# A change to a kernel

A Trainium2 kernel in raw Bass. Each change is traced through the code before it is run; then its result is given, and at the end why.

## The inputs

From the reference program:

~~~python
kernel_name = 'mk_conv_preact_d2_conv_nhwc128_f325e6'
~~~

The reference program's inputs, by name, type and shape:

~~~text
x: float32 [8, 32, 128, 128]
L0_conv_weight_real: float32 [32, 32, 128, 65]
L0_conv_weight_imag: float32 [32, 32, 128, 65]
L1_conv_norm1_w: float32 [1]
L1_conv_norm1_b: float32 [1]
L1_conv_Kcw: float32 [1, 32, 32, 17, 2]
L1_conv_Ksw: float32 [32, 1]
L1_conv_Qcw: float32 [1, 32, 32, 17, 2]
L1_conv_Qsw: float32 [32, 1]
L1_conv_Vcw: float32 [1, 32, 32, 17, 2]
L1_conv_Vsw: float32 [32, 1]
L1_conv_Pcw: float32 [32, 1, 64, 33, 2]
L1_conv_Psw: float32 [1, 32]
L1_conv_attn_w: float32 [1]
L1_conv_attn_b: float32 [1]
L1_conv_norm2_w: float32 [1]
L1_conv_norm2_b: float32 [1]
L1_conv_m0cw: float32 [1, 1, 64, 33, 2]
L1_conv_m0sw: float32 [1, 1]
L1_conv_m1cw: float32 [1, 1, 64, 33, 2]
L1_conv_m1sw: float32 [1, 1]
L1_conv_mon_w: float32 [1]
L1_conv_mon_b: float32 [1]
~~~

## The kernel

This version passes the check below. Parts that the changes do not touch are left out, as marked.

~~~python
from contextlib import ExitStack
import numpy as np
import concourse.bass as bass
from concourse import mybir
F32 = mybir.dt.float32
ALU = mybir.AluOpType
ACT = mybir.ActivationFunctionType
AX = mybir.AxisListType
B, T, N = 8, 32, 128
NH = 32
P = 128
NIMG = B * T
NF = N // 2 + 1
ND = 2 * NF
MF = 33
HM = 64
JT = 9
CH = B
CW = CH * N
GRP = 4
PERGRP = float(T * N * GRP)
PIX = N * N
EPS = 1e-5
LOW = list(range(16)) + list(range(-16, 0))
HIGH = list(range(16, 32)) + list(range(-32, -16))
KQ = 16
# ... lines 27 to 32 stand in the diff
        a = np.ascontiguousarray(a, dtype=np.float32).reshape(P, -1)
        where[name] = (at, a.shape[1])
        at += a.shape[1]
        cols.append(a)
    return np.concatenate(cols, axis=1), where
def shape_constants():
    y = np.arange(N)
    th = 2 * np.pi * np.outer(y, ROW_HF) / N
# ... lines 41 to 59 left out
    herm, turn = np.zeros((P, P)), np.zeros((P, P))
# ... lines 61 to 69 left out
    cov0 = np.where(ROW_HF == 0, 0.0, 1.0)[:, None] * np.ones((1, P))
    energy0 = cov0 * np.where(ROW_HF == -32, 0.5, 1.0)[:, None]
    wt = np.full((P, MF), 128.0)
    wt[:, 0] = 64.0
    wt[:64, :17] = 0.0
# ... lines 75 to 83 stand in the diff
    m0 = np.where((wj == 0) | (wj == 64), 1.0, 2.0)[:, None]
    k0 = np.concatenate([m0 * np.cos(tj0.T), (-m0 * np.sin(tj0.T))[1:64]], 0)
    grp = (np.arange(N)[:, None] // GRP == np.arange(N)[None, :] // GRP) / PERGRP
# ... lines 87 to 93 stand in the diff
        ("herm", herm), ("herm_y", herm_y), ("turn", turn), ("cov0", cov0), ("energy0", energy0),
        ("twos", np.full((P, P), 2.0)), ("mask", np.tile(np.eye(KQ), (P // KQ, 1))),
        ("is_re", 1.0 - ROW_C), ("is_im", 1.0 * ROW_C), ("neg_im", -1.0 * ROW_C),
        ("im_dc", (ROW_HF == 0) * 1.0 * ROW_C), ("not_im_dc", 1.0 - (ROW_HF == 0) * ROW_C),
    ])
def lay_weights(d):
    rows = np.array([(LOW + HIGH).index(h) for h in ROW_HF])
    low_rows = np.array([LOW.index(h) for h in ROW_HF[:64]])
# ... lines 102 to 118 left out
    for c, name in ((0, "r"), (1, "i")):
# ... lines 120 to 125 left out
        groups["vp"] += [("v_" + name, by_row(v)), ("vrev_" + name, mirrored(v[:, :, 0])[:, rows].T),
# ... lines 127 to 129 left out
    for name in ("Qsw", "Ksw", "Vsw", "Psw"):
        groups["small"].append((name, np.broadcast_to(d["L1_conv_" + name].reshape(1, NH), (P, NH))))
    for name in ("norm1_w", "norm1_b", "attn_w", "attn_b", "norm2_w", "norm2_b", "m0sw", "m1sw", "mon_w", "mon_b"):
        groups["small"].append((name, np.broadcast_to(d["L1_conv_" + name].reshape(1, 1), (P, 1))))
# ... lines 134 to 140 stand in the diff
    return START.get((s[0] if isinstance(s, list) else s).name, 0)
def at(s, u):
    return s[u] if isinstance(s, list) else s
def now(s, i, u, by=1):
    return at(s, u), (by * (i + 1) if isinstance(s, list) else by * (2 * i + u + 1)) + begins(s)
def prev(s, i, u, by=1):
    assert begins(s) > 0 or (u and not isinstance(s, list))
    return (s[1 - u], by * (i + u) + begins(s)) if isinstance(s, list) else (s, by * (2 * i + u) + begins(s))
def prev2(s, i, u, by=1):
    assert begins(s) > 0
    return s[u], by * i + begins(s)
def done(s, steps, by=1):
    return by * steps + begins(s)
def build(nc, x, w_all, consts, cat, weights, wat, out):
# ... lines 155 to 160 left out
    xs_d = nc.dram_tensor("xs_d", (N, 2, T, B, NF), F32).ap()
# ... lines 162 to 164 left out
    def sem(name, n=None, starts=0):
        if n is not None:
            return [sem(f"{name}{i}", None, starts) for i in range(n)]
        s = nc.alloc_semaphore(name)
        in_stage.append(s)
        if starts:
            START[s.name] = starts
            pending.append(s)
        return s
    def pool_dma_sem(name):
        return [nc.alloc_semaphore(f"{name}{u}") for u in range(2)]
    def free_all(eng):
        for s in pending:
            eng.sem_inc(s, START[s.name])
# ... lines 179 to 188 left out
    def laid_channel(t, c):
        return t[bass.ds(c, 1), :, :].rearrange("o y n -> y (o n)")
    def channel_of(t, c):
        return t[:, bass.ds(c, 1), :, :].rearrange("b o y w -> y (b o) w")
    with whole:
# ... lines 194 to 196 left out
        def K(name, lo=0, hi=P):
            a, n = cat[name]
            return cst[lo:hi, a:a + n]
        ps = [whole.enter_context(nc.psum_tensor(f"bank{i}", [P, 512], F32)) for i in range(8)]
        gn_scale = keep("gn_scale", B)
        gn_shift = keep("gn_shift", B)
        def linker(eng, link):
            count = [0]
            def run(ins):
                count[0] += 1
                ins.then_inc(link, 1)
                eng.wait_ge(link, count[0])
# ... lines 209 to 214 left out
            link(nc.vector.tensor_tensor(tmp, tmp, v, ALU.mult))
            link(nc.vector.tensor_scalar(tmp, tmp, -0.5, 1.5, ALU.mult, ALU.add))
            link(nc.vector.tensor_tensor(r, r, tmp, ALU.mult))
# ... lines 218 to 273 stand in the diff
                    link(nc.vector.tensor_tensor(tmp[:, :], mean, mean, ALU.mult))
                    link(nc.vector.tensor_tensor(var, var, tmp[:, :], ALU.subtract))
                    inv_std(dve, link, var, gn_scale[:, :], tmp[:, :], var_ready, root_ready, 1)
                    link(nc.vector.tensor_tensor(gn_shift[:, :], mean, gn_scale[:, :], ALU.mult))
# ... lines 278 to 291 stand in the diff
        end_stage()
        with ExitStack() as st:
# ... lines 294 to 405 stand in the diff
                    turn(T // 2 - 1, True)
        end_stage()
        with ExitStack() as st:
            def sb(name, cols):
                return st.enter_context(nc.sbuf_tensor(name, [P, cols], F32))
            GJ = 13
            GROUPS = NF // GJ
            SLOTS = 4
            STEPS = N // 8
# ... lines 415 to 423 left out
            x_in = sem("s2_x_in", 2)
            stored, res_free = pool_dma_sem("s2_stored"), sem("s2_res_free", 2, 1)
# ... lines 426 to 429 left out
            with nc.Block() as block:
                @block.sync
                def _(sp):
                    def load_x(n, u):
                        for f in range(2):
                            sp.dma_start(rv[u][64 * f:64 * f + 64, :, :, :].rearrange("p q b j -> p q (b j)"),
                                         xs_d[bass.ds(8 * n + 4 * f, SLOTS), :, :, :, :].rearrange("s c t b j -> (c t) s (b j)")
                                         ).then_inc(x_in[u], 16)
                    def load_w(n):
                        for g in range(GROUPS):
                            sp.wait_ge(group_ps[g], n + begins(group_ps))
                            lo = g * GJ * SLOTS * T
                            sp.dma_start(wt[:, lo:lo + GJ * SLOTS * T],
                                         w_all[bass.ds(n, 1), g, :, :].rearrange("k p n -> (k p) n")).then_inc(w_in[g], 16)
# ... lines 444 to 448 left out
                    with sp.Fori(1, STEPS // 2) as i:
                        for u in range(2):
                            for done in (made_act, made_dve):
                                sp.wait_ge(done[GROUPS - 1], 2 * i + u - 1)
# ... lines 453 to 455 left out
                def _(pool):
                    free_all(pool)
                    nc.gpsimd.memset(mov[:, :], 0.0).then_inc(cleared, 1)
                    with pool.Fori(0, STEPS // 2) as i:
                        for u in range(2):
                            for g in range(GROUPS):
                                pool.wait_ge(copied[g], 2 * i + u + 1 + begins(copied))
                            for f in range(2):
                                pool.dma_start(ds_d[bass.ds(16 * i + 8 * u + 4 * f, 4), :, :, :].rearrange("s o b n -> (s o) (b n)"),
                                               res[u][:, f * B * ND:(f + 1) * B * ND]).then_inc(stored[u], 16)
                            pool.wait_ge(*now(stored, i, u, 32))
# ... lines 467 to 529 left out
        with ExitStack() as st:
            def sb(name, cols):
                return st.enter_context(nc.sbuf_tensor(name, [P, cols], F32))
            gn2_scale, gn2_shift = keep("gn2_scale", B * 32), keep("gn2_shift", B * 32)
            xin = [sb(f"s3_x{u}", CW) for u in range(2)]
# ... lines 535 to 538 left out
            sq, zero = sb("s3_sq", CW), sb("s3_zero", 1)
            zero_ready = sem("s3_zero_ready")
            acc, acq = sb("s3_sum", CW), sb("s3_sumsq", CW)
            grp, tmp = sb("s3_grp", 512), sb("s3_tmp", 256)
            x_in, d_in, negated, stored = sem("s3_x_in", 2), sem("s3_d_in", 2), sem("s3_negated", 2), sem("s3_stored", 2, 16)
            col_ps, col_sb, row_ps, added = ([sem(f"s3_{n}{h}_", 2, 1) for h in range(2)] for n in ("col_ps", "col_sb", "row_ps", "added"))
            squared, summed, sqsummed = (sem("s3_" + n, None, 1) for n in ("squared", "summed", "sqsummed"))
            zeroed, tot_ps, lk, var_ready, root_ready = (sem("s3_" + n) for n in ("zeroed", "tot_ps", "link", "var_ready", "root_ready"))
            with nc.Block() as block:
                @block.sync
                def _(sp):
                    def load_spectrum(i, u):
                        sp.wait_ge(*prev2(col_ps[1], i, u))
                        sp.dma_start(sp_in[u][:, :], ds_d[:, bass.ds(2 * i + u, 1), :, :].rearrange("s o b n -> s (o b n)")
                                     ).then_inc(d_in[u], 16)
                    def turn(i, last):
                        for u in range(2):
# ... lines 556 to 562 stand in the diff
                    turn(T // 2 - 1, True)
                @block.gpsimd
                def _(pool):
                    def negate(i, u):
                        pool.wait_ge(*now(d_in, i, u, 16))
                        pool.wait_ge(*prev2(col_ps[1], i, u))
# ... lines 569 to 581 left out
                def _(pe):
                    def cols(i, u):
# ... lines 584 to 587 left out
                        for h in range(2):
                            pe.wait_ge(*prev2(col_sb[h], i, u))
# ... lines 590 to 593 left out
                            last.then_inc(col_ps[h][u], 1)
                    def turn(i, last_turn):
                        for u in range(2):
                            if not (last_turn and u):
                                cols(i + u, 1 - u)
                            for h in range(2):
                                pe.wait_ge(*now(col_sb[h], i, u))
# ... lines 601 to 604 left out
                                last.then_inc(row_ps[h][u], 1)
# ... lines 606 to 609 left out
                    for h in range(2):
                        pe.wait_ge(added[h][0], done(added[h], T // 2))
                        pe.wait_ge(added[h][1], done(added[h], T // 2))
                    pe.wait_ge(summed, done(summed, T))
                    pe.wait_ge(sqsummed, done(sqsummed, T))
                    for k in range(2):
                        nc.tensor.matmul(ps[4 + k][:, :], K("ones"), acc[:, k * 512:(k + 1) * 512], start=True, stop=True)
                        last = nc.tensor.matmul(ps[6 + k][:, :], K("ones"), acq[:, k * 512:(k + 1) * 512], start=True, stop=True)
                    last.then_inc(tot_ps, 1)
                @block.scalar
                def _(act):
                    def halves(i, u):
                        for h in range(2):
                            act.wait_ge(*now(col_ps[h], i, u))
                            act.wait_ge(*prev2(row_ps[h], i, u))
                            nc.scalar.copy(half[u][h][:, :], ps[2 * u + h][:, :]).then_inc(col_sb[h][u], 1)
                    def turn(i, last):
                        for u in range(2):
                            if not (last and u):
                                halves(i + u, 1 - u)
                            for h in range(2):
                                act.wait_ge(*now(added[h], i, u))
                            act.dma_start(laid_channel(x1_d, 2 * i + u), x1[u][:, :]).then_inc(stored[u], 16)
                            act.wait_ge(*prev(sqsummed, i, u))
                            nc.scalar.activation(sq[:, :], x1[u][:, :], ACT.Square).then_inc(squared, 1)
# ... lines 635 to 688 left out
        turned = ExitStack()
# ... lines 690 to 701 left out
        def forward_cols(pe, i, u, h, rf, row_sb, col_ps, col_free):
            pe.wait_ge(*now(row_sb[h], i, u))
            pe.wait_ge(*prev(col_free[h], i, u))
            for k in range(4):
                o = ps[4 + h][:, k * 2 * MF:(k + 1) * 2 * MF]
                for part, name in ((0, "ga"), (1, "gb")):
                    for q in range(4):
                        rows = slice(32 * q, 32 * q + 32)
# ... lines 710 to 712 left out
        def copy_rows(eng, copy, scale, i, u, h, rf, row_ps, row_sb, col_ps):
# ... lines 714 to 716 left out
            turned = four[:, :, N:2 * N].rearrange("w n (g c k) -> w n g c k", g=4, c=2)
# ... lines 718 to 721 left out
        with ExitStack() as st:
            def sb(name, cols):
                return st.enter_context(nc.sbuf_tensor(name, [P, cols], F32))
            xin = [sb(f"s4_x{u}", CW) for u in range(2)]
            g = [sb(f"s4_g{u}", CW) for u in range(2)]
            sq = sb("s4_sq", CW)
            rf = [sb(f"s4_rowft{u}", CH * 2 * N)[:, :].rearrange("w (n r) -> w n r", n=CH) for u in range(2)]
            x_in, scaled, stored = sem("s4_x_in", 2), sem("s4_scaled", 2, 1), sem("s4_stored", 2, 16)
            g_ready, squared, reduced = sem("s4_g_ready"), sem("s4_squared", 2, 1), sem("s4_reduced", None, 1)
            row_ps, col_ps = ([sem(f"s4_{n}{h}_", 2, s) for h in range(2)] for n, s in (("row_ps", 1), ("col_ps", 1)))
            row_sb = sem("s4_row_sb", 2, 1)
            col_sb = sem("s4_col_sb", 2, 1)
            small_in = sem("s4_small_in")
            with nc.Block() as block:
# ... lines 736 to 760 left out
                def _(pe):
                    def rows(i, u):
# ... lines 763 to 765 left out
                    def turn(i, last):
                        for u in range(2):
                            if not (last and u):
                                rows(i + u, 1 - u)
                            for h in range(2):
                                forward_cols(pe, i, u, h, rf[u], row_sb, col_ps, col_sb)
# ... lines 772 to 781 left out
                def _(act):
                    def store(i, u):
                        act.wait_ge(*now(g_ready, i, u))
                        act.dma_start(channel_of(g_d, 2 * i + u), g[u][:, :]).then_inc(stored[u], 16)
                    def rows(i, u):
# ... lines 787 to 790 left out
                    def turn(i, last):
                        for u in range(2):
                            if not (last and u):
                                store(i + u, 1 - u)
                                rows(i + u, 1 - u)
                                square(i + u, 1 - u)
                            copy_cols(act, nc.scalar.copy, i, u, 0)
# ... lines 798 to 806 left out
                def _(dve):
                    def rows(i, u):
                        copy_rows(dve, nc.vector.tensor_copy, nc.vector.tensor_scalar_mul, i, u, 1, rf[u], row_ps, row_sb, col_ps)
                    def turn(i, last):
                        for u in range(2):
                            dve.wait_ge(*now(squared, i, u))
                            nc.vector.tensor_reduce(per_image(img_sumsq[:, :], i, u), sq[:, :].rearrange("y (n w) -> y n w", n=CH), AX.X,
                                                    ALU.add).then_inc(reduced, 1)
                            if not (last and u):
                                rows(i + u, 1 - u)
                            copy_cols(dve, nc.vector.tensor_copy, i, u, 1)
# ... lines 818 to 822 left out
        with ExitStack() as st:
            def sb(name, cols):
                return st.enter_context(nc.sbuf_tensor(name, [P, cols], F32))
# ... lines 826 to 852 left out
            with nc.Block() as block:
# ... lines 854 to 860 left out
                    nc.tensor.matmul(ps[0][:, 0:NIMG], K("ones"), img_sum[:, :], start=True, stop=True)
                    nc.tensor.matmul(ps[0][:, NIMG:2 * NIMG], K("ones"), img_sumsq[:, :], start=True, stop=True)
# ... lines 863 to 896 left out
                def _(act):
# ... lines 898 to 907 left out
                    with act.Fori(0, TU) as i:
                        for u in range(2):
                            act.wait_ge(*prev2(prod_ready, i, u))
                            for j in range(JT):
                                last = nc.scalar.activation(part[u][:, j * NIMG:(j + 1) * NIMG], LU3[:, j, :], ACT.Copy,
                                                            scale=g_r[:, bass.ds((2 * i + u) * JT + j, 1)])
# ... lines 914 to 1046 left out
                        link(nc.vector.scalar_tensor_tensor(m, m, r[:, NIMG + gb:NIMG + gb + 1], K("ident"), ALU.mult, ALU.add))
# ... lines 1048 to 1050 left out
            def sb(name, cols):
                return st.enter_context(nc.sbuf_tensor(name, [P, cols], F32))
# ... lines 1053 to 1149 left out
                        nc.tensor.matmul(ps[7][:, g * P:(g + 1) * P], flat[g][:, :], K("ident"), start=True, stop=True).then_inc(turned_ps[g], 1)
# ... lines 1151 to 1231 left out
            def sb(name, cols):
                return st.enter_context(nc.sbuf_tensor(name, [P, cols], F32))
# ... lines 1234 to 1290 left out
            def sb(name, cols):
                return st.enter_context(nc.sbuf_tensor(name, [P, cols], F32))
# ... lines 1293 to 1319 left out
                    def transpose(i, u):
                        pe.wait_ge(*now(g_in, i, u, 16))
                        pe.wait_ge(*prev2(t_sb, i, u))
                        for g in range(2):
                            last = nc.tensor.matmul(ps[u][:, g * P:(g + 1) * P], gs[u][:, g * P:(g + 1) * P], K("ident"),
                                                    start=True, stop=True)
                        last.then_inc(t_ps[u], 1)
# ... lines 1327 to 1333 left out
                    def turn(i, u):
                        pe.wait_ge(*now(y_sb, i, u))
                        pe.wait_ge(*prev2(c_sb, i, u))
                        nc.tensor.matmul(ps[4 + u][:, 0:NIMG], K("turn"), ys[u][:, :], start=True, stop=True).then_inc(j_ps[u], 1)
# ... lines 1338 to 1360 left out
                        last = nc.tensor.matmul(ps[7][0:1, NIMG + g * P:NIMG + (g + 1) * P], mix_const[:, g:g + 1], K("ident"),
                                                start=True, stop=True)
# ... lines 1363 to 1453 left out
            def sb(name, cols):
                return st.enter_context(nc.sbuf_tensor(name, [P, cols], F32))
# ... lines 1456 to 1489 left out
                    def turn(i, last):
                        for u in range(2):
                            if not (last and u):
                                rows(i + u, 1 - u)
                            for h in range(2):
                                inverse_cols(pe, i, u, h, half[u][h], half_sb, ps[4 + 2 * u + h], prev2(taken[h], i, u), out_ps)
# ... lines 1496 to 1504 left out
                    def turn(i, last):
                        for u in range(2):
                            if not (last and u):
                                halves(i + u, 1 - u)
                            act.wait_ge(*now(y_ready, i, u, 2))
                            act.dma_start(laid_channel(y_d, 2 * i + u), y[u][:, :]).then_inc(stored[u], 16)
                            act.wait_ge(*prev(reduced, i, u))
                            nc.scalar.activation(sq[:, :], y[u][:, :], ACT.Square).then_inc(squared, 1)
# ... lines 1513 to 1549 left out
        with ExitStack() as st:
            def sb(name, cols):
                return st.enter_context(nc.sbuf_tensor("s10_" + name, [P, cols], F32))
# ... lines 1553 to 1556 left out
            sq = sb("sq", CW)
# ... lines 1558 to 1566 left out
            row_ps, col_ps = ([lsem(f"{n}{h}_", 2, s) for h in range(2)] for n, s in (("row_ps", 0), ("col_ps", 1)))
# ... lines 1568 to 1573 left out
            squared, reduced, zeroed = lsem("squared"), lsem("reduced", None, 1), lsem("zeroed")
            m_stored = lsem("m_stored", 2, 16)
            tot_ps, var_ready, root_ready, lk = (lsem(n) for n in ("tot_ps", "var_ready", "root_ready", "link"))
            MR, MI = SM("m1_r"), SM("m1_i")
            with nc.Block() as block:
# ... lines 1579 to 1626 left out
                def _(pe):
                    nc.tensor.matmul(ps[0][:, 0:NIMG], K("ones"), img_sum[:, :], start=True, stop=True)
                    nc.tensor.matmul(ps[0][:, NIMG:2 * NIMG], K("ones"), img_sumsq[:, :], start=True, stop=True).then_inc(tot_ps, 1)
# ... lines 1630 to 1636 left out
                    def rows(i, u):
# ... lines 1638 to 1640 left out
                    def cols(i, u):
                        for h in range(2):
                            forward_cols(pe, i, u, h, rf[u], row_sb, col_ps, spec_done)
                    def turn(i, last):
                        for u in range(2):
                            more = not (last and u)
                            if more:
                                inv_rows(i + u, 1 - u)
                            rows(i, u)
                            if more:
                                inv_cols(i + u, 1 - u)
                            cols(i, u)
# ... lines 1653 to 1673 left out
                    def turn(i, last):
                        for u in range(2):
                            more = not (last and u)
                            if more:
                                halves(i + u, 1 - u)
                            copy_rows(act, nc.scalar.copy, nc.scalar.mul, i, u, 1, rf[u], row_ps, row_sb, col_ps)
                            if more:
                                gelu(i + u, 1 - u)
                            act.wait_ge(*prev(reduced, i, u))
                            nc.scalar.activation(sq[:, :], v[u][:, :], ACT.Square).then_inc(squared, 1)
# ... lines 1684 to 1769 left out
        with ExitStack() as st:
            def sb(name, cols):
                return st.enter_context(nc.sbuf_tensor("s11_" + name, [P, cols], F32))
# ... lines 1773 to 1783 left out
            stored, finished = lsem("stored", 2, 16), lsem("finished", 2, 1)
# ... lines 1785 to 1787 left out
            herm_ps, herm_sb, tot_ps, var_ready, root_ready, lk, zeroed, const_ready = (
# ... lines 1789 to 1791 left out
            with nc.Block() as block:
# ... lines 1793 to 1827 left out
                def _(pe):
                    nc.tensor.matmul(ps[2][:, 0:NIMG], K("herm"), conv1_3[:, :, 0], start=True, stop=True).then_inc(herm_ps, 1)
                    nc.tensor.matmul(ps[0][:, 0:NIMG], K("ones"), img_sum[:, :], start=True, stop=True)
                    nc.tensor.matmul(ps[0][:, NIMG:2 * NIMG], K("ones"), img_sumsq[:, :], start=True, stop=True)
# ... lines 1832 to 1836 left out
                    def rows(i, u):
# ... lines 1838 to 1840 left out
                    def turn(i, last):
                        for u in range(2):
                            if not (last and u):
                                rows(i + u, 1 - u)
                            for h in range(2):
                                inverse_cols(pe, i, u, h, half[u][h], half_sb, ps[4 + 2 * u + h], prev2(taken[h], i, u), out_ps)
# ... lines 1847 to 1851 left out
                def _(act):
# ... lines 1853 to 1860 left out
                    def scale_y(i, u):
                        act.wait_ge(*now(t_in["y"], i, u, 16))
                        for n in range(CH):
                            w = slice(n * N, (n + 1) * N)
                            last = nc.scalar.activation(tin["y"][u][:, w], tin["y"][u][:, w], ACT.Copy,
                                                        scale=a_scale[:, bass.ds(2 * i + u + T * n, 1)])
                        last.then_inc(y_scaled[u], 1)
                    def turn(i, last):
                        for u in range(2):
                            if not (last and u):
                                halves(i + u, 1 - u)
                                scale_y(i + u, 1 - u)
                            act.wait_ge(*now(finished, i, u))
                            act.dma_start(laid_channel(out, 2 * i + u), res[u][:, :]).then_inc(stored[u], 16)
# ... lines 1875 to 1879 left out
                    for u in range(2):
                        act.wait_ge(stored[u], done(stored, NT, 16))
                @block.vector
                def _(dve):
                    tt, ts, stt = nc.vector.tensor_tensor, nc.vector.tensor_scalar, nc.vector.scalar_tensor_tensor
                    link = linker(dve, lk)
                    dve.wait_ge(tot_ps, 1)
# ... lines 1887 to 1908 left out
                    dve.sem_inc(const_ready, 1)
                    with dve.Fori(0, NT) as i:
                        for u in range(2):
                            dve.wait_ge(*now(x_added, i, u))
                            dve.wait_ge(*prev2(stored, i, u, 16))
# ... lines 1914 to 1920 left out
                            for n in range(CH):
                                w = slice(n * N, (n + 1) * N)
                                c = bass.ds(2 * i + u + T * n, 1)
                                last_m = stt(res[u][:, w], tin["m"][u][:, w], m_scale[:, c], res[u][:, w], ALU.mult, ALU.add)
                            last_m.then_inc(finished[u], 1)
def kernel(**inputs):
    import concourse.bacc as _bacc
    from concourse.bass_utils import run_bass_kernel_spmd as _run
    nc = _bacc.Bacc("TRN2", target_bir_lowering=False, num_devices=1)
# ... lines 1930 to 1936 stand in the diff
    ap = {k: nc.dram_tensor(k, a.shape, F32, kind="ExternalInput").ap() for k, a in arrays.items()}
    out = nc.dram_tensor("out_0", (T, N, CW), F32, kind="ExternalOutput").ap()
    build(nc, ap["in_x"], ap["in_w"], ap["in_consts"], cat, ap["in_weights"], wat, out)
    r = _run(nc, [arrays], core_ids=[0])
    return np.ascontiguousarray(r.results[0]["out_0"].reshape(T, N, B, N).transpose(2, 0, 1, 3))
~~~

## The check

Each version is built for the chip and then run in the instruction-level simulator with its race detector on. The run must end, and the outputs must be finite and agree with the reference within bounds. A version can fail by a data race, a semaphore race, a deadlock, NaN or inf, wrong values, a read of memory that it has not written, or a refusal by the build. The simulator fills memory that was never written with NaN and refuses most reads of bytes that still belong to an earlier tile.

## Change 1, to the kernel above

~~~diff
--- before.py
+++ after.py
@@ -27,6 +27,7 @@
 QUARTERS = [(LOW + HIGH)[KQ * g:KQ * g + KQ] for g in range(4)]
 ROW_HF = np.array([QUARTERS[g][k] for g in range(4) for c in range(2) for k in range(KQ)])
 ROW_C = np.array([c for g in range(4) for c in range(2) for k in range(KQ)])
+SPEC_KY = np.array(list(range(64)) + [64] + [-k for k in range(1, 64)])
 def pack(parts):
     at, cols, where = 0, [], {}
     for name, a in parts:
@@ -75,9 +76,9 @@
     wt[(ROW_HF == -32) & (ROW_C == 1), 0] = 0.0
     lw = np.full((P, JT), 128.0)
     lw[:64, 0] = 64.0
-    hf = (np.arange(N) + 64) % N
-    t0 = 2 * np.pi * np.outer(y, hf) / N
-    g1 = np.concatenate([np.cos(t0), -np.sin(t0)], 1) / N
+    t0 = 2 * np.pi * np.outer(y, SPEC_KY) / N
+    up = 2 * np.pi * np.outer(y, np.arange(64)) / N
+    g1 = np.concatenate([np.cos(up), np.cos(np.pi * y)[:, None], -np.sin(up)[:, 1:]], 1) / N
     wj = 64 - np.arange(NF)
     tj0 = 2 * np.pi * np.outer(y, wj) / N
     ar, ai = np.cos(tj0) / N, -np.sin(tj0) / N
@@ -87,7 +88,7 @@
     return pack([
         ("f1", f1), ("ga", np.concatenate([fr, -fi], 1)), ("gb", np.concatenate([fi, fr], 1)),
         ("inv_re", inv_re), ("inv_im", inv_im), ("inv_w", inv_w), ("sym", sym), ("wt", wt), ("lw", lw),
-        ("g1", g1), ("g2a", np.concatenate([ar, ai], 1)), ("g2b", np.concatenate([-ai, ar], 1)),
+        ("g1", g1), ("g2", np.concatenate([ar, ai], 1)), ("above0", (np.arange(P) % 64 > 0) * 1.0),
         ("cos0", np.cos(t0.T)), ("sin0", np.sin(t0.T)), ("k0", k0), ("grp", grp),
         ("ones", np.ones((P, P))), ("ident", np.eye(P)),
         ("batch", (np.arange(P)[:, None] // (P // B) == np.arange(B)[None, :]) * 1.0),
@@ -134,7 +135,8 @@
     parts = groups["small"] + groups["qk"] + groups["vp"]
     return pack(parts)
 def lay_mixer(w_re, w_im):
-    w = np.stack([np.asarray(w_re), np.asarray(w_im)], 0).reshape(2, T, T, 16, 2, 4, 5, 13)
+    rows = (SPEC_KY + 64) % N
+    w = np.stack([np.asarray(w_re)[:, :, rows], np.asarray(w_im)[:, :, rows]], 0).reshape(2, T, T, 16, 2, 4, 5, 13)
     return np.ascontiguousarray(w.transpose(3, 6, 4, 0, 1, 7, 5, 2)).reshape(16, 5, P, 13 * 4 * T)
 START = {}
 def begins(s):
@@ -218,56 +220,52 @@
         with ExitStack() as st:
             def sb(name, cols):
                 return st.enter_context(nc.sbuf_tensor(name, [P, cols], F32))
-            SW = 2 * CW
-            STEPS = 2 * PIX // SW
-            xin = [sb(f"s0_x{u}", SW) for u in range(2)]
-            sq = [sb(f"s0_q{u}", SW) for u in range(2)]
-            acc, acq = sb("s0_sum", SW), sb("s0_sumsq", SW)
-            x_flat = x.rearrange("b (q t) y w -> (b q) (t y w)", t=2)
+            xin = [sb(f"s0_x{u}", CW) for u in range(4)]
+            sq = [sb(f"s0_q{u}", CW) for u in range(2)]
+            tot = sb("s0_tot", 512)
             cols, grp, tmp = sb("s0_cols", 16), sb("s0_grp", 16), sb("s0_tmp", 8)
-            const_in, zeroed, col_ps = sem("const_in"), sem("s0_zeroed"), sem("s0_col_ps")
-            x_in = sem("s0_x_in", 2)
-            squared, summed, sqsummed = (sem("s0_" + n, 2, 1) for n in ("squared", "summed", "sqsummed"))
+            const_in, col_ps, tot_ps, tot_sb = sem("const_in"), sem("s0_col_ps"), sem("s0_tot_ps"), sem("s0_tot_sb")
+            x_in, summed = sem("s0_x_in", 4), sem("s0_summed", 4, 1)
+            sq_act, sq_dve = sem("s0_sq_act", 4), sem("s0_sq_dve", 4)
             lk, col_sb, grp_ps, var_ready, root_ready = (
                 sem("s0_" + n) for n in ("link", "col_sb", "grp_ps", "var_ready", "root_ready"))
             with nc.Block() as block:
                 @block.sync
                 def _(sp):
+                    for n in range(4):
+                        sp.dma_start(xin[n][:, :], x[n, :, :]).then_inc(x_in[n], 16)
                     sp.dma_start(cst[:, :], consts).then_inc(const_in, 16)
-                    with sp.Fori(0, STEPS // 2) as i:
-                        for u in range(2):
-                            sp.wait_ge(*prev2(summed, i, u))
-                            sp.wait_ge(*prev2(squared, i, u))
-                            sp.dma_start(xin[u][:, :], x_flat[:, bass.ds((2 * i + u) * SW, SW)]).then_inc(x_in[u], 16)
+                    with sp.Fori(1, T // 4) as i:
+                        for n in range(4):
+                            sp.wait_ge(summed[n], i + begins(summed))
+                            sp.dma_start(xin[n][:, :], x[bass.ds(4 * i + n, 1), :, :].rearrange("o y n -> y (o n)")).then_inc(x_in[n], 16)
                 @block.gpsimd
                 def _(pool):
                     free_all(pool)
                 @block.scalar
                 def _(act):
-                    with act.Fori(0, STEPS // 2) as i:
-                        for u in range(2):
-                            act.wait_ge(*now(x_in, i, u, 16))
-                            act.wait_ge(*prev2(sqsummed, i, u))
-                            nc.scalar.activation(sq[u][:, :], xin[u][:, :], ACT.Square).then_inc(squared[u], 1)
+                    with act.Fori(0, T // 4) as i:
+                        for n in range(4):
+                            act.wait_ge(x_in[n], 16 * (i + 1))
+                            act.wait_ge(summed[(n + 2) % 4], i + n // 2 - 1 + begins(summed))
+                            nc.scalar.activation(sq[n % 2][:, 0:512], xin[n][:, 0:512], ACT.Square).then_inc(sq_act[n], 1)
                     act.wait_ge(var_ready, 1)
                     nc.scalar.activation(gn_scale[:, :], grp[:, 8:16], ACT.Sqrt).then_inc(root_ready, 1)
                 @block.vector
                 def _(dve):
-                    nc.vector.memset(acc[:, :], 0.0).then_inc(zeroed, 1)
-                    nc.vector.memset(acq[:, :], 0.0).then_inc(zeroed, 1)
-                    dve.wait_ge(zeroed, 2)
-                    with dve.Fori(0, STEPS // 2) as i:
-                        for u in range(2):
-                            dve.wait_ge(*now(x_in, i, u, 16))
-                            dve.wait_ge(*prev(summed, i, u))
-                            nc.vector.tensor_tensor(acc[:, :], acc[:, :], xin[u][:, :], ALU.add).then_inc(summed[u], 1)
-                            dve.wait_ge(*now(squared, i, u))
-                            dve.wait_ge(*prev(sqsummed, i, u))
-                            nc.vector.tensor_tensor(acq[:, :], acq[:, :], sq[u][:, :], ALU.add).then_inc(sqsummed[u], 1)
+                    with dve.Fori(0, T // 4) as i:
+                        for n in range(4):
+                            dve.wait_ge(x_in[n], 16 * (i + 1))
+                            dve.wait_ge(summed[(n + 2) % 4], i + n // 2 - 1 + begins(summed))
+                            nc.vector.tensor_tensor(sq[n % 2][:, 512:1024], xin[n][:, 512:1024], xin[n][:, 512:1024], ALU.mult
+                                                    ).then_inc(sq_dve[n], 1)
                     link = linker(dve, lk)
+                    dve.wait_ge(tot_ps, 1)
+                    nc.vector.tensor_copy(tot[:, :], ps[0][:, :]).then_inc(tot_sb, 1)
                     dve.wait_ge(col_ps, 1)
-                    link(nc.vector.tensor_copy(cols[:, 0:8], ps[0][:, 0:8]))
-                    nc.vector.tensor_copy(cols[:, 8:16], ps[2][:, 0:8]).then_inc(col_sb, 1)
+                    for q in range(4):
+                        last = nc.vector.tensor_copy(cols[:, 4 * q:4 * q + 4], ps[2 + q][:, 0:4])
+                    last.then_inc(col_sb, 1)
                     dve.wait_ge(grp_ps, 1)
                     link(nc.vector.tensor_copy(grp[:, :], ps[1][:, 0:16]))
                     mean, var = grp[:, 0:8], grp[:, 8:16]
@@ -278,14 +276,30 @@
                     link(nc.vector.tensor_scalar_mul(gn_shift[:, :], gn_shift[:, :], -1.0))
                 @block.tensor
                 def _(pe):
+                    def add_up(i, n, start=False, stop=False):
+                        pe.wait_ge(x_in[n], 16 * (i + 1))
+                        pe.wait_ge(sq_act[n], i + 1)
+                        pe.wait_ge(sq_dve[n], i + 1)
+                        for q, t in enumerate((xin[n], xin[n], sq[n % 2], sq[n % 2])):
+                            last = nc.tensor.matmul(ps[0][32 * q:32 * q + 32, :], K("ones")[:, 0:32], t[:, 512 * (q % 2):512 * (q % 2) + 512],
+                                                    start=start, stop=stop, tile_position=(0, 32 * q))
+                        last.then_inc(summed[n], 1)
                     pe.wait_ge(const_in, 16)
-                    for u in range(2):
-                        pe.wait_ge(summed[u], done(summed, STEPS // 2))
-                        pe.wait_ge(sqsummed[u], done(sqsummed, STEPS // 2))
-                    for bank, t in ((0, acc), (2, acq)):
-                        for j in range(SW // N):
-                            last = nc.tensor.matmul(ps[bank][:, 0:B], t[:, j * N:(j + 1) * N], K("batch"),
-                                                    start=(j == 0), stop=(j == SW // N - 1))
+                    for n in range(4):
+                        add_up(0, n, start=(n == 0))
+                    with pe.Fori(1, T // 4 - 1) as i:
+                        for n in range(4):
+                            add_up(i, n)
+                    for n in range(4):
+                        add_up(T // 4 - 1, n, stop=(n == 3))
+                    pe.wait_ge(summed[3], done(summed, T // 4))
+                    pe.sem_inc(tot_ps, 1)
+                    pe.wait_ge(tot_sb, 1)
+                    for q in range(4):
+                        for k in range(4):
+                            rows = slice(32 * q, 32 * q + 32)
+                            last = nc.tensor.matmul(ps[2 + q][:, k:k + 1], tot[rows, k * N:(k + 1) * N], K("ident")[rows, 32 * q:32 * q + 1],
+                                                    start=True, stop=True, tile_position=(32 * q, 0))
                     last.then_inc(col_ps, 1)
                     pe.wait_ge(col_sb, 1)
                     nc.tensor.matmul(ps[1][:, 0:16], K("grp"), cols[:, :], start=True, stop=True).then_inc(grp_ps, 1)
@@ -294,112 +308,136 @@
             def sb(name, cols):
                 return st.enter_context(nc.sbuf_tensor(name, [P, cols], F32))
             xin = [sb(f"s1_x{u}", CW) for u in range(2)]
-            rowft = [sb(f"s1_rowft{u}", B * 2 * N) for u in range(2)]
-            spec = [sb(f"s1_spec{u}", B * ND) for u in range(2)]
-            rf = [t[:, :].rearrange("w (b r) -> w b r", b=B) for t in rowft]
-            row_act, row_dve, row_ready, col_ps, row_ps = ([sem(f"s1_{n}{h}_", 2, s) for h in range(2)] for n, s in (
-                ("row_act", 1), ("row_dve", 1), ("row_ready", 0), ("col_ps", 1), ("row_ps", 1)))
-            col_act, col_dve = ([sem(f"s1_{n}{h}", 2, 1) for h in range(2)] for n in ("col_act", "col_dve"))
-            x_in, stored = sem("s1_x_in", 2), sem("s1_stored", 2, 32)
+            rowft = [sb(f"s1_rowft{u}", CW) for u in range(2)]
+            cross = [sb(f"s1_cross{u}", 4 * ND) for u in range(2)]
+            spec = [sb(f"s1_spec{u}", 2 * 4 * ND) for u in range(2)]
+            rf = [t[:, :].rearrange("w (e a b r) -> w b a e r", e=2, a=4, b=2) for t in rowft]
+            turned = [t[:, :].rearrange("p (a c j) -> p a c j", a=4, c=2) for t in cross]
+            sv = [t[:, :].rearrange("p (f c a j) -> p f a c j", f=2, c=2, a=4) for t in spec]
+            x_in, stored, row_ps = sem("s1_x_in", 2), sem("s1_stored", 2, 64), sem("s1_row_ps", 2, 1)
+            row_act, row_dve, row_dc = sem("s1_row_act", 2, 1), sem("s1_row_dve", 2, 1), sem("s1_row_dc", 2)
+            even_ps, odd_ps = ([sem(f"s1_{n}{h}_", 2, s) for h in range(2)] for n, s in (("even_ps", 1), ("odd_ps", 0)))
+            odd_sb, plus, minus = ([sem(f"s1_{n}{h}_", 2, s) for h in range(2)] for n, s in (("odd_sb", 1), ("plus", 1), ("minus", 1)))
+            edge = sem("s1_edge", 2, 4)
             with nc.Block() as block:
                 @block.sync
                 def _(sp):
-                    with sp.Fori(0, T // 2) as i:
-                        for u in range(2):
-                            sp.wait_ge(*prev2(row_ps[1], i, u))
-                            sp.dma_start(xin[u][:, :], channel_of(x, 2 * i + u)).then_inc(x_in[u], 16)
+                    def store(i, u):
+                        for h in range(2):
+                            sp.wait_ge(*now(plus[h], i, u))
+                            sp.wait_ge(*now(minus[h], i, u))
+                        sp.wait_ge(*now(edge, i, u, 4))
+                        for f in range(2):
+                            for par in range(2):
+                                p = slice(64 * par, 64 * par + 64)
+                                sp.dma_start(xs_d[64 * f:64 * f + 64, :, bass.ds(2 * i + u, 1), 4 * par:4 * par + 4, :
+                                                  ].rearrange("s c t b j -> s (t c) (b j)"),
+                                             spec[u][p, f * 4 * ND:(f + 1) * 4 * ND].rearrange("p (c n) -> p c n", c=2)
+                                             ).then_inc(stored[u], 16)
+                    def load(i, u):
+                        sp.wait_ge(*prev2(row_ps, i, u))
+                        sp.dma_start(xin[u][:, :], laid_channel(x, 2 * i + u)).then_inc(x_in[u], 16)
+                    load(0, 0)
+                    load(0, 1)
+                    with sp.Fori(0, T // 2 - 1) as i:
+                        for u in range(2):
+                            load(i + 1, u)
+                            store(i, u)
+                    for u in range(2):
+                        store(T // 2 - 1, u)
+                    for u in range(2):
+                        sp.wait_ge(stored[u], done(stored, T // 2, 64))
                 @block.gpsimd
                 def _(pool):
                     free_all(pool)
+                    with pool.Fori(0, T // 2) as i:
+                        for u in range(2):
+                            for h in range(2):
+                                pool.wait_ge(*now(minus[h], i, u))
+                            for p in (0, 64):
+                                nc.gpsimd.tensor_copy(sv[u][p:p + 1, 1, :, 0, :], turned[u][p:p + 1, :, 1, :]).then_inc(edge[u], 1)
+                                nc.gpsimd.tensor_scalar(sv[u][p:p + 1, 1, :, 1, :], turned[u][p:p + 1, :, 0, :], -1.0, None, ALU.mult
+                                                        ).then_inc(edge[u], 1)
                 @block.tensor
                 def _(pe):
                     def rows(i, u):
                         pe.wait_ge(*now(x_in, i, u, 16))
-                        for h in range(2):
-                            pe.wait_ge(*prev(row_act[h], i, u))
-                            pe.wait_ge(*prev(row_dve[h], i, u))
-                            for k in range(4):
-                                b = 4 * h + k
-                                last = nc.tensor.matmul(ps[2 * h + k // 2][:, (k % 2) * 256:(k % 2) * 256 + 256],
-                                                        xin[u][:, b * N:(b + 1) * N], K("g1"), start=True, stop=True)
-                            last.then_inc(row_ps[h][u], 1)
+                        pe.wait_ge(*prev2(row_act, i, u))
+                        pe.wait_ge(*prev2(row_dve, i, u))
+                        for b in range(B):
+                            last = nc.tensor.matmul(ps[2 * u + b // 4][:, (b % 4) * N:(b % 4) * N + N],
+                                                    xin[u][:, b * N:(b + 1) * N], K("g1"), start=True, stop=True)
+                        last.then_inc(row_ps[u], 1)
                     def turn(i, last_turn):
                         for u in range(2):
                             if not (last_turn and u):
                                 rows(i + u, 1 - u)
+                            pe.wait_ge(*now(row_act, i, u))
+                            pe.wait_ge(*now(row_dc, i, u))
                             for h in range(2):
-                                pe.wait_ge(*now(row_ready[h], i, u))
-                                pe.wait_ge(*prev(col_act[h], i, u))
-                                pe.wait_ge(*prev(col_dve[h], i, u))
-                                for k in range(4):
-                                    b = 4 * h + k
-                                    o = ps[4 + 2 * h + k // 2][:, (k % 2) * ND:(k % 2) * ND + ND]
-                                    nc.tensor.matmul(o, rf[u][:, b, 0:N], K("g2a"), start=True, stop=False)
-                                    last = nc.tensor.matmul(o, rf[u][:, b, N:2 * N], K("g2b"), start=False, stop=True)
-                                last.then_inc(col_ps[h][u], 1)
+                                pe.wait_ge(*prev(odd_sb[h], i, u))
+                                for k in range(2):
+                                    last = nc.tensor.matmul(ps[6 + h][:, k * ND:(k + 1) * ND], rowft[u][:, 512 + (2 * h + k) * N:512 + (2 * h + k + 1) * N], K("g2"),
+                                                            start=True, stop=True)
+                                last.then_inc(odd_ps[h][u], 1)
+                                pe.wait_ge(*prev(minus[h], i, u))
+                                for k in range(2):
+                                    last = nc.tensor.matmul(ps[4 + h][:, k * ND:(k + 1) * ND], rowft[u][:, (2 * h + k) * N:(2 * h + k + 1) * N], K("g2"),
+                                                            start=True, stop=True)
+                                last.then_inc(even_ps[h][u], 1)
                     rows(0, 0)
                     with pe.Fori(0, T // 2 - 1) as i:
                         turn(i, False)
                     turn(T // 2 - 1, True)
-                def copy_spectrum(eng, op, k, i, u, h, done):
-                    eng.wait_ge(*now(col_ps[h], i, u))
-                    o = spec[u][:, :].rearrange("s (c b j) -> s b c j", c=2, b=B)[:, 4 * h + 2 * k:4 * h + 2 * k + 2, :, :]
-                    v = ps[4 + 2 * h + k][:, 0:2 * ND].rearrange("s (b c j) -> s b c j", b=2, c=2)
-                    op(o, v).then_inc(done[h][u], 1)
                 @block.scalar
                 def _(act):
                     def rows(i, u):
-                        for h in range(2):
-                            act.wait_ge(*now(row_ps[h], i, u))
-                            act.wait_ge(*prev2(col_ps[h], i, u))
-                            for k in range(2):
-                                b = 4 * h + k
-                                last = nc.scalar.activation(rf[u][:, b, :], ps[2 * h][:, k * 256:k * 256 + 256], ACT.Copy,
-                                                            scale=gn_scale[:, b:b + 1])
-                            last.then_inc(row_act[h][u], 1)
-                    def turn(i, last):
-                        for u in range(2):
-                            if not (last and u):
+                        act.wait_ge(*now(row_ps, i, u))
+                        act.wait_ge(*prev2(even_ps[1], i, u))
+                        for b in range(4):
+                            last = nc.scalar.activation(rf[u][:, 0, b], ps[2 * u][:, b * N:(b + 1) * N].rearrange("w (e r) -> w e r", e=2), ACT.Copy, scale=gn_scale[:, b:b + 1])
+                        last.then_inc(row_act[u], 1)
+                    def turn(i, last_turn):
+                        for u in range(2):
+                            if not (last_turn and u):
                                 rows(i + u, 1 - u)
-                            act.wait_ge(*prev2(stored, i, u, 32))
+                            act.wait_ge(*prev2(edge, i, u, 4))
                             for h in range(2):
-                                copy_spectrum(act, nc.scalar.copy, 0, i, u, h, col_act)
-                            for h in range(2):
-                                act.wait_ge(*now(col_act[h], i, u))
-                                act.wait_ge(*now(col_dve[h], i, u))
-                            for c in range(2):
-                                act.dma_start(xs_d[:, c, bass.ds(2 * i + u, 1), :, :].rearrange("s t b j -> s (t b j)"),
-                                              spec[u][:, c * B * NF:(c + 1) * B * NF]).then_inc(stored[u], 16)
+                                act.wait_ge(*now(odd_ps[h], i, u))
+                                act.wait_ge(*prev2(minus[h], i, u))
+                                v = ps[6 + h][:, 0:2 * ND].rearrange("p (a c j) -> p a c j", a=2, c=2)
+                                o = turned[u][:, 2 * h:2 * h + 2]
+                                nc.scalar.mul(o[:, :, 0, :], v[:, :, 1, :], -1.0)
+                                nc.scalar.copy(o[:, :, 1, :], v[:, :, 0, :]).then_inc(odd_sb[h][u], 1)
                     rows(0, 0)
                     with act.Fori(0, T // 2 - 1) as i:
                         turn(i, False)
                     turn(T // 2 - 1, True)
-                    for u in range(2):
-                        act.wait_ge(stored[u], done(stored, T // 2, 32))
                 @block.vector
                 def _(dve):
                     def rows(i, u):
-                        for h in range(2):
-                            dve.wait_ge(*now(row_ps[h], i, u))
-                            dve.wait_ge(*prev2(col_ps[h], i, u))
-                            for k in range(2):
-                                b = 4 * h + 2 + k
-                                last = nc.vector.tensor_scalar(rf[u][:, b, :], ps[2 * h + 1][:, k * 256:k * 256 + 256],
-                                                               gn_scale[:, b:b + 1], None, ALU.mult)
-                            last.then_inc(row_dve[h][u], 1)
-                        for h in range(2):
-                            dve.wait_ge(*now(row_act[h], i, u))
-                            dve.wait_ge(*now(row_dve[h], i, u))
-                            dc = rf[u][:, 4 * h:4 * h + 4, 64:65]
-                            nc.vector.tensor_tensor(dc, dc, gn_shift[:, 4 * h:4 * h + 4].rearrange("w (b o) -> w b o", o=1),
-                                                    ALU.add).then_inc(row_ready[h][u], 1)
-                    def turn(i, last):
-                        for u in range(2):
-                            if not (last and u):
+                        dve.wait_ge(*now(row_ps, i, u))
+                        dve.wait_ge(*prev2(even_ps[1], i, u))
+                        nc.vector.tensor_tensor(rf[u][:, 1], ps[2 * u + 1][:, :].rearrange("w (a e r) -> w a e r", a=4, e=2),
+                                                gn_scale[:, 4:8].unsqueeze(2).unsqueeze(3).broadcast_to([P, 4, 2, 64]), ALU.mult).then_inc(row_dve[u], 1)
+                        dve.wait_ge(*now(row_act, i, u))
+                        dve.wait_ge(*now(row_dve, i, u))
+                        dc = rf[u][:, :, :, 0, 0]
+                        nc.vector.tensor_tensor(dc, dc, gn_shift[:, :].rearrange("w (b a) -> w b a", b=2), ALU.add).then_inc(row_dc[u], 1)
+                    def turn(i, last_turn):
+                        for u in range(2):
+                            if not (last_turn and u):
                                 rows(i + u, 1 - u)
-                            dve.wait_ge(*prev2(stored, i, u, 32))
+                            dve.wait_ge(*prev2(stored, i, u, 64))
                             for h in range(2):
-                                copy_spectrum(dve, nc.vector.tensor_copy, 1, i, u, h, col_dve)
+                                a = slice(2 * h, 2 * h + 2)
+                                v = ps[4 + h][:, 0:2 * ND].rearrange("p (a c j) -> p a c j", a=2, c=2)
+                                dve.wait_ge(*now(odd_sb[h], i, u))
+                                dve.wait_ge(*now(even_ps[h], i, u))
+                                nc.vector.scalar_tensor_tensor(sv[u][:, 0, a], turned[u][:, a], K("above0"), v, ALU.mult, ALU.add
+                                                               ).then_inc(plus[h][u], 1)
+                                nc.vector.scalar_tensor_tensor(sv[u][:, 1, a], turned[u][:, a], -1.0, v, ALU.mult, ALU.add
+                                                               ).then_inc(minus[h][u], 1)
                     rows(0, 0)
                     with dve.Fori(0, T // 2 - 1) as i:
                         turn(i, False)
@@ -556,7 +594,7 @@
                             if not (last and u):
                                 load_spectrum(i + u, 1 - u)
                             sp.wait_ge(*prev2(added[1], i, u))
-                            sp.dma_start(xin[u][:, :], channel_of(x, 2 * i + u)).then_inc(x_in[u], 16)
+                            sp.dma_start(xin[u][:, :], laid_channel(x, 2 * i + u)).then_inc(x_in[u], 16)
                     load_spectrum(0, 0)
                     with sp.Fori(0, T // 2 - 1) as i:
                         turn(i, False)
@@ -1930,7 +1968,7 @@
     consts, cat = shape_constants()
     weights, wat = lay_weights(inputs)
     arrays = {
-        "in_x": np.ascontiguousarray(inputs["x"]),
+        "in_x": np.ascontiguousarray(np.asarray(inputs["x"]).transpose(1, 2, 0, 3)).reshape(T, N, CW),
         "in_w": lay_mixer(inputs["L0_conv_weight_real"], inputs["L0_conv_weight_imag"]),
         "in_consts": consts, "in_weights": weights,
     }
~~~

### Trace

1. The diff, in order.
 - `SPEC_KY` is new: row order 0..63, 64, -1..-63.
 - `g1` shrinks to 128 columns; `g2a`/`g2b` become `g2`; `above0` is new; `lay_mixer` reorders rows by `SPEC_KY`.
 - Stage 0: `xin` has 4 tiles of CW=1024, `sq` has 2, and there is a new `tot`. PE accumulates into `ps[0]` by quadrant. The semaphores are `x_in`[4], `summed`[4] starting at 1, `sq_act`[4] and `sq_dve`[4].
 - Stage 0 tail: PE writes `ps[2..5]`, then `cols`.
 - Stage 1: `rowft`, `cross`, `spec`, banks 0-7, `row_act/row_dve/row_dc`, `even_ps/odd_ps/odd_sb/plus/minus/edge`. SP stores, and Pool patches edge rows.
 - Stage 3 `xin` loads use `laid_channel`; `in_x` becomes (T, N, CW).

2. Constants. Columns 0..63 of `g1` are cos(ky·y), column 64 is cos(πy), and 65..127 are -sin for k=1..63, so 128 in total. `(SPEC_KY + 64) % N` maps ky to the centred row, which matches the old `hf` order. `cos0`/`sin0` follow `t0`. Nothing is missing here: `K("g2a")` and `K("g2b")` leave the printed stage 1 along with their entries.

3. Stage 0 sums. `add_up` writes `ps[0][32*q:32*q+32, :]`: K=128, M=32, N=512, which is one bank. q=0,1 sum x for batches 0-3 and 4-7, and q=2,3 sum the squares. Does `start` for four q in one bank clear a neighbour? The Trainium skill's PSUM page states that the clear covers the bank × quadrants written, and the four groups sit in different quadrants, so each survives. `start` is set only at step 0.

4. Stage 0 tail. `tot[rows, k*N:(k+1)*N]` as stationary (K=32, M=128) against `K("ident")[rows, 32*q:32*q+1]` picks row 32q, so `cols[:, 4q+k]` is the per-w sum. Columns 0-7 are sums and 8-15 squares, as `grp` expects. Row tiles q write different banks 2..5, so no two row tiles share a bank.

5. Stage 0 reuse of `xin`. SP waits `summed[n] >= i + begins(summed)` with i from 1. At i=1 this is 2: the start of 1 plus the `add_up` of step n. PE's `add_up` itself waited on `sq_act[n]` and `sq_dve[n]`, so the ACT and DVE reads of `xin[n]` are covered too.

6. Stage 0 reuse of `sq`. There are two tiles, picked by `n % 2`, so step s=4i+n overwrites what step s-2 squared. Its last reader is `add_up` of step s-2, which increments `summed[(n+2)%4]`. The wait on both ACT and DVE is `summed[(n + 2) % 4], i + n // 2 - 1 + begins(summed)`. Is the value high enough?
 - `summed[m]` holds 1 after `free_all`, and 1+j+1 after PE's pass j.
 - i=0, n=0: the wait value is 0; no earlier user.
 - i=0, n=1: also 0; no earlier user.
 - i=0, n=2: the wait is on `summed[0] >= 0+1-1+1 = 1`. The start alone gives 1. PE's read of `sq[0]` for step 0 is complete only at 2.
 - i=0, n=3: `summed[1] >= 1`, needed 2.
 - i=1, n=0: `summed[2] >= 1-1+1 = 1`, needed 2.
 - i=4, n=2: `summed[0] >= 5`. Pass 4 of n=0 brings 6, so 5 proves only pass 3.
 - i=7, n=3: `summed[1] >= 8`, needed 9.
 The value is one short on every trip.

7. Does another line order the overwrite? ACT's other wait is `x_in[n]`. For i=0 the four loads are issued by SP with no wait on PE, so `x_in[2] >= 16` says nothing about `add_up(0, 0)`. In later passes `x_in[n]` at 16(i+1) implies that step s-4 is summed, still not s-2. ACT's own queue order does not cover PE's read. PE at step 0 additionally sits behind `pe.wait_ge(const_in, 16)`, and that load is issued after the four x loads, so PE tends to start later than ACT and DVE reach n=2. Nothing closes it.

8. Effect. ACT writes `sq[0][:, 0:512]` and DVE writes `sq[0][:, 512:1024]` for step 2, unordered with PE's q=2,3 matmuls reading `sq[0]` for step 0. The per-n counters `sq_act`/`sq_dve` order the square before the read, but not the read before the next square. PE can therefore sum image 2's squares in place of image 0's, giving a wrong variance as well. The missing edge is a plain write-after-read on SBUF.

9. Stage 1, layout. `rowft` is (e a b r); `rf[u][:, 0, b]` and the 3-D view of the bank are both [w, 2, 64]. The stationary slice of 128 columns is (b, r), so partitions 64·b + r. `turned` holds (-O_im, O_re); E+iO and E-iO give ±ky. At r=0 the odd part is Nyquist, masked in `plus` by `above0`, and Pool writes it over the `minus` rows 0 and 64 after waiting on `minus`. The algebra holds.

10. Stage 1, waits. Four stores of 16 match `stored` starting at 64 and `prev2(..)` by 64 per pass. Pool increments `edge` 4 times per use, matching by=4. ACT's rewrite of `turned[u]` waits `prev2(edge)` and `prev2(minus)`. The `rowft[u]` rewrite waits `prev2(even_ps[1])`, the last reader in PE order. Banks 4-7 are freed by `prev(minus)` and `prev(odd_sb)`. Pool touches only SBUF. No fault appears here.

11. Stage 3. `laid_channel(x1_d, ..)` already uses this form, and `in_x` is now transposed to (T, N, B·N), so the same columns arrive.

12. Weighing. One fault stands, in the first stage and independent of schedule: the `sq` wait in steps 6-7 is one short, so ACT and DVE overwrite squares PE may still be reading. Wrong values would follow, but the unordered access is met first by the race detector. The forecast is a data race on `s0_q0`/`s0_q1`.

Verdict before the run: it fails with a data race (chance of passing: 3 in 100).

### Result

The version was refused by the build.

~~~text
AssertionError: scalar_tensor_tensor: out lowers to [[1040, 128], [65, 2], [260, 2], [1, 65]], which has 3 free dimensions of more than one element; the compiler back end takes at most two besides the partition dimension (contiguous dimensions merge: slice or rearrange the operand so that they do, or issue one scalar_tensor_tensor per outer index) (the compiler back end: "ScalarTensorTensor instruction requires 2D or 3D inputs")
  line 1977, in kernel: build(nc, ap["in_x"], ap["in_w"], ap["in_consts"], cat, ap["in_weights"], wat, out)
  line 416, in build: @block.vector
  line 443, in _: turn(i, False)
  line 437, in turn: nc.vector.scalar_tensor_tensor(sv[u][:, 0, a], turned[u][:, a], K("above0"), v, ALU.mult, ALU.add
~~~

## Trying a fix

The message rejects the `plus` output at line 437. `sv` views `spec` as (f c a j), so for two batches its free dimensions are a=[65, 2], c=[260, 2] and j=[1, 65]. Since c lies outside a in memory, none merge. The change's new `scalar_tensor_tensor` takes all three, and `minus` has the same output shape. Fixing c leaves adjacent a and j runs in the output and two dimensions in each input. Splitting over c keeps the layout that the stores need; the increment belongs on each pair's last instruction. Separately, steps 6 and 7 hold: the stage-0 ACT and DVE waits need `summed` at i + n // 2 + 1, yet ask for i + n // 2. Dropping the -1 from both closes that race, which the build refusal kept from showing.

~~~diff
--- before.py
+++ after.py
@@ -248,5 +248,5 @@
                         for n in range(4):
                             act.wait_ge(x_in[n], 16 * (i + 1))
-                            act.wait_ge(summed[(n + 2) % 4], i + n // 2 - 1 + begins(summed))
+                            act.wait_ge(summed[(n + 2) % 4], i + n // 2 + begins(summed))
                             nc.scalar.activation(sq[n % 2][:, 0:512], xin[n][:, 0:512], ACT.Square).then_inc(sq_act[n], 1)
                     act.wait_ge(var_ready, 1)
@@ -257,5 +257,5 @@
                         for n in range(4):
                             dve.wait_ge(x_in[n], 16 * (i + 1))
-                            dve.wait_ge(summed[(n + 2) % 4], i + n // 2 - 1 + begins(summed))
+                            dve.wait_ge(summed[(n + 2) % 4], i + n // 2 + begins(summed))
                             nc.vector.tensor_tensor(sq[n % 2][:, 512:1024], xin[n][:, 512:1024], xin[n][:, 512:1024], ALU.mult
                                                     ).then_inc(sq_dve[n], 1)
@@ -435,8 +435,12 @@
                                 dve.wait_ge(*now(odd_sb[h], i, u))
                                 dve.wait_ge(*now(even_ps[h], i, u))
-                                nc.vector.scalar_tensor_tensor(sv[u][:, 0, a], turned[u][:, a], K("above0"), v, ALU.mult, ALU.add
-                                                               ).then_inc(plus[h][u], 1)
-                                nc.vector.scalar_tensor_tensor(sv[u][:, 1, a], turned[u][:, a], -1.0, v, ALU.mult, ALU.add
-                                                               ).then_inc(minus[h][u], 1)
+                                for c in range(2):
+                                    last = nc.vector.scalar_tensor_tensor(sv[u][:, 0, a, c, :], turned[u][:, a, c, :], K("above0"),
+                                                                          v[:, :, c, :], ALU.mult, ALU.add)
+                                last.then_inc(plus[h][u], 1)
+                                for c in range(2):
+                                    last = nc.vector.scalar_tensor_tensor(sv[u][:, 1, a, c, :], turned[u][:, a, c, :], -1.0,
+                                                                          v[:, :, c, :], ALU.mult, ALU.add)
+                                last.then_inc(minus[h][u], 1)
                     rows(0, 0)
                     with dve.Fori(0, T // 2 - 1) as i:
~~~

Each vector instruction now has at most two free dimensions, and both semaphores keep one increment per use. The stage-0 waits are met by the start count for the first two steps and afterwards by PE two steps back, so no cycle arises. No buffer is added. The remaining risk is a later fault that the refusal hid, in the quadrant sums, the edge rows or a left-out use of the reshaped input; a pass is likelier. Chance of passing: 80 in 100.

The patched version passed the check.

The run confirms that the patched version builds and passes; it was not run on a chip. Splitting over c cures the refusal and turns two instructions per half into four. The two `summed` waits add the order that two `sq` tiles need. No run tested either hunk alone, so the race stays shown by recounting the counts. The words "Each vector instruction" above hold only for the split `scalar_tensor_tensor` instructions: the `tensor_tensor` into `rf[u][:, 1]` keeps three free dimensions, and the build takes it.

## Why change 1 failed

The limit comes from the message: at most two free dimensions of more than one element for each `scalar_tensor_tensor` operand, counted after contiguous dimensions merge. The removed `copy_spectrum` also wrote an output with three such free dimensions, but through `nc.scalar.copy` and `nc.vector.tensor_copy`, so this limit did not apply to it.

For the second fault, a tile may be rewritten only once its last reader is ordered before the write. The old stage 0 had that order from its `prev2` wait on `sqsummed`.

On a chip. The build refuses this version, so no program exists and nothing reaches a chip.

The trace in hindsight. Step 9 missed the fault. Its algebra of `plus` and `minus` is right, and the patched version keeps it, but the step lowered no operand. Writing out the steps of the view `"p (f c a j) -> p f a c j"` would have shown three free dimensions that do not merge, since the printed code gives every name and size; the limit of two comes from the message.

Step 12 ranked wrongly: a refusal by the build precedes anything the race detector could meet, and "One fault stands" should have been two.

Steps 6 and 7 recount correctly, and no run reached that race. In the patched version the wait at i=0, n=2 asks for 2, which `add_up(0, 0)` brings, while at i=0, n=0 it asks for 1, which the starting value meets.

To carry over. When a change gives `scalar_tensor_tensor` a rearranged view, write the [step, count] list of each operand, merge the contiguous dimensions, and count the free ones of more than one element against two. Do this before ranking any race, since the build comes first.
